# A change to a kernel

A Trainium2 kernel in raw Bass. Each change is traced through the code before it is run; then its result is given, and at the end why.

## The inputs

From the reference program:

~~~python
kernel_name = 'mk_conv_preact_d2_conv_nhwc512_r2_5e03ec'
_drawn_inputs = setup_inputs
def setup_inputs(seed: int=0):
    np.random.seed(seed)
    _w = jnp.asarray
    def _rec_inputs():
        import jax
        import jax.numpy as jnp
        _gk = jax.random.key(seed)
        x = -0.0003929 + 0.9999 * jax.random.normal(jax.random.fold_in(_gk, 1), (8, 32, 32, 256), jnp.float32)
        return x
    x = _rec_inputs()
    def _L0_conv_setup():
        import jax, jax.numpy as jnp
        import numpy as np
        DIM = 256
        NUM_HEADS = 8
        B, NW, W = (8, 32, 32)
        key = jax.random.key(seed)
        k1, k2, k3 = jax.random.split(key, 3)
        x = jax.random.normal(k1, (B, NW, W, DIM), dtype=jnp.float32)
        w_qkv = jax.random.normal(k2, (DIM, 3 * DIM), dtype=jnp.float32) * DIM ** (-0.5)
        w_proj = jax.random.normal(k3, (DIM, DIM), dtype=jnp.float32) * DIM ** (-0.5)
        b_proj = jnp.zeros((DIM,), dtype=jnp.float32)
        return {'x': x, 'w_qkv': w_qkv, 'w_proj': w_proj, 'b_proj': b_proj}
    _L0_conv_all = _L0_conv_setup()
    _L0_conv_in = {k: v for k, v in _L0_conv_all.items() if k in ('w_qkv', 'w_proj', 'b_proj')}
    del _L0_conv_all
    def _L1_conv_setup():
        import jax, jax.numpy as jnp
        import numpy as np
        key = jax.random.key(seed)
        k1, k2, k3, k4, k5 = jax.random.split(key, 5)
        B, H, W, C = (4, 32, 32, 256)
        ratio = 8
        d = C // ratio
        x = jax.random.normal(k1, (B, H, W, C), dtype=jnp.float32)
        Wq = jax.random.normal(k2, (C, d), dtype=jnp.float32) * np.sqrt(2.0 / C)
        Wk = jax.random.normal(k3, (C, d), dtype=jnp.float32) * np.sqrt(2.0 / C)
        Wv = jax.random.normal(k4, (C, C), dtype=jnp.float32) * np.sqrt(2.0 / C)
        gamma = jax.random.normal(k5, (1,), dtype=jnp.float32)
        return {'x': x, 'Wq': Wq, 'Wk': Wk, 'Wv': Wv, 'gamma': gamma}
    _L1_conv_all = _L1_conv_setup()
    _L1_conv_in = {k: v for k, v in _L1_conv_all.items() if k in ('Wq', 'Wk', 'Wv', 'gamma')}
    del _L1_conv_all
    return {'x': x, 'L0_conv_w_qkv': _L0_conv_in['w_qkv'], 'L0_conv_w_proj': _L0_conv_in['w_proj'], 'L0_conv_b_proj': _L0_conv_in['b_proj'], 'L1_conv_Wq': _L1_conv_in['Wq'], 'L1_conv_Wk': _L1_conv_in['Wk'], 'L1_conv_Wv': _L1_conv_in['Wv'], 'L1_conv_gamma': _L1_conv_in['gamma']}
def setup_inputs(seed=0):
    import zlib
    import numpy as np
    out = dict(_drawn_inputs(seed))
    spreads = {'L0_conv_b_proj': (0.0, 0.1)}
    factors = {}
    for name, (base, spread) in spreads.items():
        noise = np.random.default_rng([zlib.crc32(name.encode()), seed]).standard_normal(out[name].shape)
        drawn = base * np.exp(spread * noise) if base else spread * noise
        out[name] = jnp.asarray(drawn.astype(out[name].dtype))
    for name, factor in factors.items():
        out[name] = (out[name] * factor).astype(out[name].dtype)
    return out
~~~

## The kernel

This version passes the check below. Parts that the changes do not touch are left out, as marked.

~~~python
import concourse.bass as bass
from concourse import mybir
from contextlib import ExitStack
F32 = mybir.dt.float32
F16 = mybir.dt.float16
ALU = mybir.AluOpType
ACT = mybir.ActivationFunctionType
X = mybir.AxisListType.X
P = 128
IMAGES, TOKENS, CH = 8, 1024, 256
TILES = TOKENS // P
CT = CH // P
CHUNK = 512
CHUNKS = TOKENS // CHUNK
TPC = CHUNK // P
# ... lines 16 to 21 stand in the diff
ROW_SCALE = 2.0 ** 15
def nth(b, per, n):
    return b * per + n
def build(nc, x, w_qkv, w_proj, b_proj, wq1, wk1, wv1, gamma, ident_d, group_d, masks_d, out):
    x_v = x.rearrange("b (t y) w c -> b t (y w) c", t=TILES)
    out_v = out.rearrange("b (t y) w c -> b t (y w) c", t=TILES)
    with ExitStack() as ctx:
        def sb(name, shape, dt=F32):
            return ctx.enter_context(nc.sbuf_tensor(name, shape, dt))
# ... lines 31 to 37 stand in the diff
        wqkv_h, wqkv_l = sb("wqkv_h", [P, CT, 3 * CH], F16), sb("wqkv_l", [P, CT, 3 * CH], F16)
        wp_h, wp_l = sb("wp_h", [P, CT, CH], F16), sb("wp_l", [P, CT, CH], F16)
        wqk1_h, wqk1_l = sb("wqk1_h", [P, CT, P], F16), sb("wqk1_l", [P, CT, P], F16)
        wv1_h, wv1_l = sb("wv1_h", [P, CT, CH], F16), sb("wv1_l", [P, CT, CH], F16)
# ... lines 42 to 55 stand in the diff
        a_xT = sb("a_xT", [P, CT, TOKENS])
        a_nh, a_nl = sb("a_nh", [P, CT, TOKENS], F16), sb("a_nl", [P, CT, TOKENS], F16)
        qkT = sb("qkT", [P, 4, TOKENS])
        v_tok = sb("v_tok", [P, TILES, CH])
        before_turn = sb("before_turn", [P, CHUNKS * TPC * CH])
        s32 = before_turn[:].rearrange("p (c n) -> p c n", c=CHUNKS)
        o_src = before_turn[:].bitcast(F16).rearrange("p (u s l g n) -> p u s l g n", u=2, s=4, l=2, g=2)
        turned = sb("turned", [P, CHUNKS * TPC * CH])
        pT = turned[:].rearrange("p (c n) -> p c n", c=CHUNKS)
        o_dst = turned[:].bitcast(F16).rearrange("p (r u l g n) -> p r u l g n", r=4, u=2, l=2, g=2)
        diag = sb("diag", [P, 2, 4, TOKENS])
# ... lines 67 to 72 stand in the diff
        y_part = qk_h[:].bitcast(F32).rearrange("p (u n) -> p u n", u=2)
        qk_hl = sb("qk_hl", [P, TOKENS], F16)
        q_stack = sb("q_stack", [P, TOKENS], F16)
        k_stack = sb("k_stack", [P, TOKENS], F16)
        v_h, v_l = sb("v_h", [P, TILES, VCOL], F16), sb("v_l", [P, TILES, VCOL], F16)
        max_neg = sb("max_neg", [P, TILES])
        max_hl = sb("max_hl", [P, TILES, 2], F16)
        ident_h = sb("ident_h", [P, P], F16)
        e32 = sb("e32", [P, 2, TOKENS])
# ... lines 82 to 90 stand in the diff
        wqk1_f = stage[:, 2048:2304].rearrange("p (a n) -> p a n", a=CT)
        wv1_f = stage[:, 2304:2816].rearrange("p (a n) -> p a n", a=CT)
        scaled = [(wqkv_f, wqkv_h[:], wqkv_l[:], 0), (wp_f, wp_h[:], wp_l[:], 1),
                  (wqk1_f[:, :, 0:64], wqk1_h[:, :, 0:64], wqk1_l[:, :, 0:64], 2),
                  (wqk1_f[:, :, 64:128], wqk1_h[:, :, 64:128], wqk1_l[:, :, 64:128], 3), (wv1_f, wv1_h[:], wv1_l[:], 4)]
        pa = ctx.enter_context(nc.psum_tensor("pa", [P, 4, CHUNK], F32))
# ... lines 97 to 103 stand in the diff
        s_wmax = sem("s_wmax")
        s_wmaxT = sem("s_wmaxT")
        s_diag = sem("s_diag")
        s_unit_ps = sem("s_unit_ps")
        s_unit = sem("s_unit")
# ... lines 109 to 112 left out
        a_load = [sem(f"a_load{c}") for c in range(CHUNKS)]
# ... lines 114 to 122 left out
        a_kd = [sem(f"a_kd{c}") for c in range(CHUNKS)]
# ... lines 124 to 131 left out
        a_pd = [sem(f"a_pd{c}") for c in range(CHUNKS)]
# ... lines 133 to 156 left out
        b_part = sem("b_part")
        b_y = sem("b_y")
        b_out = [sem(f"b_out{j}") for j in range(4)]
        n_ = {k: {e: sem(f"{k}n_{e}") for e in (
            "tr",
# ... lines 162 to 176 stand in the diff
        )} for k in "ab"}
        bufs = {"a": dict(src=xin, xT=a_xT, nh=a_nh, nl=a_nl, **norm["a"], **{"s_" + k: v for k, v in n_["a"].items()}),
                "b": dict(src=x1, xT=b_xT, nh=b_nh, nl=b_nl, **norm["b"], **{"s_" + k: v for k, v in n_["b"].items()})}
        def after(eng, s, value):
            if not (isinstance(value, int) and value <= 0):
# ... lines 182 to 192 left out
                peeled(first, i)
                peeled(second, i)
        def image(b, n):
            return isinstance(b, int) and b == n
        def turn_bank(k, b, j):
# ... lines 198 to 207 stand in the diff
            (lh, ll), (rh, rl) = lhs, rhs
            nc.tensor.matmul(out_ap, lh, rh, start=start, stop=False)
            nc.tensor.matmul(out_ap, lh, rl, start=False, stop=False)
            return nc.tensor.matmul(out_ap, ll, rh, start=False, stop=stop)
        def last_image(b):
# ... lines 213 to 215 left out
        def result_bank(b, it):
            if last_image(b):
                return pa[:, it, :] if it < 4 else pb[:, (it - 2) % 4, :]
            if next_to_last(b) and it < 4:
                return pa[:, it, :]
            return pb[:, 2 + it % 2, :]
        def out_banks(g):
            return pa[:, 2 * g:2 * g + 2, :].rearrange("p a (n i us) -> p (a n) us i", i=4, us=8)
        def out_parts(part, g):
            return o_src.rearrange("p u s l g (n i) -> p l g n (u s) i", i=4)[:, part, g]
        def store_pair(eng, b, j):
            dst = out_v[b] if isinstance(b, int) else out_v[bass.ds(b, 1)].rearrange("o t p c -> (o t) p c")
            eng.wait_ge(b_y, nth(b, 8, 2 * j + 2))
            eng.nop(nofuse=True)
            eng.dma_start(dst[2 * j:2 * j + 2].rearrange("t p c -> p t c"), y[:, 2 * j:2 * j + 2, :]).then_inc(b_out[j], 16)
        def k_spread(eng, b, c):
            eng.wait_ge(a_ke, nth(b, 4, 2 * c + 2))
            eng.nop(nofuse=True)
            after(eng, a_o, nth(b, 1, 0))
            eng.nop(nofuse=True)
# ... lines 236 to 239 left out
        def p_spread(eng, b, c, ws=range(4)):
            eng.wait_ge(a_pt, nth(b, 2, c + 1))
            eng.nop(nofuse=True)
            eng.wait_ge(a_s, nth(b, 2, 2))
            eng.nop(nofuse=True)
# ... lines 245 to 247 left out
        def a_regroup(eng, b, rs):
            eng.wait_ge(a_ol, nth(b, 2, 2))
            eng.nop(nofuse=True)
            after(eng, a_y, nth(b, 4, 0))
            eng.nop(nofuse=True)
# ... lines 253 to 257 left out
        def _(sp):
            sp.dma_start(ident[:], ident_d).then_inc(s_turn, 16)
            def load(b):
                for c in range(CHUNKS):
                    after(sp, n_["a"]["tr"], nth(b, 4, 0))
                    sp.nop(nofuse=True)
                    after(sp, a_xb, nth(b, 1, 0))
                    sp.nop(nofuse=True)
# ... lines 266 to 268 left out
            def b_stacks(b):
                sp.wait_ge(b_qkl, nth(b, 2, 2))
                sp.nop(nofuse=True)
                after(sp, b_st, nth(b, 8, 0))
                sp.nop(nofuse=True)
# ... lines 274 to 297 left out
            sp.nop(nofuse=True)
# ... lines 299 to 312 left out
        def _(pe):
            def transposes(k, b, jobs):
                u = bufs[k]
                for j in jobs:
                    c, ct = divmod(j, CT)
                    if k == "a":
                        pe.wait_ge(a_load[c], nth(b, 16, 16))
                        if image(b, 1):
# ... lines 321 to 323 left out
                    else:
                        pe.wait_ge(a_x1, nth(b, 4, 2 * (c + 1)))
                        if image(b, 0) and j < 2:
                            pe.wait_ge(a_x1, 3 + j)
                        elif j < 2:
                            after(pe, b_vl, nth(b, 4, j - 1))
                        else:
                            pe.wait_ge(u["s_xt"], nth(b, 4, j - 1))
                    for t in range(TPC):
# ... lines 333 to 346 stand in the diff
                    last = split3(out_ap, (wh[:, ct, cols], wl[:, ct, cols]), (nh[:, ct, tok], nl[:, ct, tok]),
                                  start=(ct == 0), stop=(ct == CT - 1))
                return last
            def project(out_ap, lhs, wh, wl, cols):
                for ct in range(CT):
                    last = split3(out_ap, (lhs[0][:, ct], lhs[1][:, ct]), (wh[:, ct, cols], wl[:, ct, cols]),
                                  start=(ct == 0), stop=(ct == CT - 1))
                return last
            def a_project_qk(b, c, ds):
                for d in ds:
                    pe.wait_ge(n_["a"]["nl"], nth(b, 4, 2 * c + 2))
                    if c == 0 and image(b, 1):
                        pe.wait_ge(a_sub, 1 + d // 2)
                    elif c == 0:
                        after(pe, a_ol, nth(b, 2, 0))
                    elif d < 2:
                        pe.wait_ge(a_qe, nth(b, 4, d + 1))
                    elif isinstance(b, int) and b < 2:
# ... lines 365 to 367 left out
                    project_T(pa[:, d, :], wqkv_h, wqkv_l, slice(d * P, (d + 1) * P), c, a_nh, a_nl).then_inc(a_qk, 1)
            def a_project_v(b, js):
                for j in js:
                    if image(b, 0) and j < 2:
                        pe.wait_ge(n_["a"]["xt"], 4 + j + 1)
                    elif j < 2:
                        after(pe, b_exp, nth(b, 8, -8))
                    else:
                        pe.wait_ge(a_ve, nth(b, 4, j - 1))
                    for t in range(2):
                        tok = slice((2 * j + t) * P, (2 * j + t + 1) * P)
                        last = project(pb[:, j % 2, t * CH:(t + 1) * CH], (a_nh[:, :, tok], a_nl[:, :, tok]),
                                       wqkv_h, wqkv_l, slice(2 * CH, 3 * CH))
                    last.then_inc(a_v, 1)
            def a_scores(b):
                pe.wait_ge(a_qe, nth(b, 4, 4))
                pe.nop(nofuse=True)
                if image(b, 1):
                    pe.wait_ge(a_ol, nth(b, 2, 0))
                    pe.nop(nofuse=True)
                for c in range(CHUNKS):
                    pe.wait_ge(a_kd[c], nth(b, 64, 64))
                    pe.nop(nofuse=True)
                for t in range(TILES):
                    for g in range(2):
                        for w in range(4):
                            n = t * 4 + w
                            tok = slice(n * WIN, (n + 1) * WIN)
                            col = (2 * (t % 2) + g) * P
                            last = nc.tensor.matmul(pa[32 * w:32 * w + 32, t // 2, col:col + P].rearrange("p (r k) -> p r k", r=4),
# ... lines 398 to 400 left out
            def a_output(b, b_next, c):
                if c == 0:
                    pe.wait_ge(a_sub, nth(b, 2, 2))
                    pe.nop(nofuse=True)
                    if image(b, 0):
                        pe.wait_ge(a_qe, nth(b, 4, 8))
                        pe.nop(nofuse=True)
                        pe.wait_ge(a_ke, nth(b, 4, 8))
                        pe.nop(nofuse=True)
# ... lines 410 to 418 stand in the diff
                    for g in range(2):
                        for r in range(4):
                            h = 4 * g + r
                            blk = ((t % TPC) * HEADS + h) * WIN
                            col = (t % TPC) * P
                            last = nc.tensor.matmul(pa[32 * r:32 * r + 32, 2 * g + c, col:col + P].rearrange("p (w q) -> p w q", w=4),
                                                    v_tok[:, t, h * DH:(h + 1) * DH], diag[:, c, :, blk:blk + WIN], start=True, stop=True)
                if c == CHUNKS - 1:
                    last.then_inc(a_o, 1)
            def a_projection(b, b_next, js):
                for j in js:
# ... lines 430 to 432 left out
                    elif b_next and not image(b, 0):
# ... lines 434 to 439 left out
            def b_project_qk(b, b_next, c):
                pe.wait_ge(n_["b"]["nl"], nth(b, 4, 2 * c + 2))
                if b_next:
# ... lines 443 to 445 left out
                project_T(pb[:, c, :], wqk1_h, wqk1_l, slice(0, P), c, b_nh, b_nl).then_inc(b_qk, 1)
            def b_project_v(b, js):
                for j in js:
                    if j < 2:
                        after(pe, b_part, nth(b, 8, j - 1))
                    else:
                        pe.wait_ge(b_vl, nth(b, 4, j - 1))
                    for t in range(2):
                        tok = slice((2 * j + t) * P, (2 * j + t + 1) * P)
                        last = project(pb[:, 2 + j % 2, t * CH:(t + 1) * CH], (b_nh[:, :, tok], b_nl[:, :, tok]), wv1_h, wv1_l, slice(0, CH))
                    last.then_inc(b_v, 1)
            def b_energy(b, it, b_next):
# ... lines 458 to 462 left out
                for c in range(CHUNKS):
                    last = nc.tensor.matmul(pb[:, c, :], k_stack[0:96, it * P:(it + 1) * P],
                                            q_stack[0:96, c * CHUNK:(c + 1) * CHUNK], start=True, stop=True)
                last.then_inc(b_s, 1)
            def b_max_rows(b):
                pe.wait_ge(b_mxl, nth(b, 1, 1))
                for it in range(TILES):
                    last = nc.tensor.matmul(pb[96:98, it // TPC, (it % TPC) * P:(it % TPC + 1) * P],
                                            max_hl[:, it, :], ident_h[:], start=True, stop=True)
                last.then_inc(b_row, 1)
            def b_energy_T(b, jt):
# ... lines 474 to 477 left out
                for c in range(CHUNKS):
                    last = nc.tensor.matmul(pb[:, c, :], q_stack[0:98, jt * P:(jt + 1) * P],
                                            k_stack[0:98, c * CHUNK:(c + 1) * CHUNK], start=True, stop=True)
                last.then_inc(b_st, 1)
            def b_output(b, it, b_next, jts=range(TILES)):
# ... lines 483 to 486 left out
                elif next_to_last(b) and it < 4:
                    pe.wait_ge(b_el, nth(b, 8, jts[-1] + 1))
                elif next_to_last(b):
                    if it >= 6:
                        pe.wait_ge(b_part, nth(b, 8, it - 1))
                elif jts[0] == 0:
# ... lines 493 to 503 left out
            def first(i, b, o, m, f):
# ... lines 505 to 508 left out
                    if o and b and not next_to_last(i - 1): b_output(i - 1, it, b, range(4, 8))
                    if f and it == 1: transposes("a", i + 2, range(4))
                    if b and it >= 1: b_energy(i, (0, 2, 3)[it - 1], m)
                for it in range(4, 8):
                    if o and last_image(i - 1):
                        if it >= 6: b_output(i - 1, it, b)
# ... lines 515 to 523 stand in the diff
                    if b and it < 7: b_energy(i, it, m)
            def outputs_behind(b, jts, its=range(6)):
                for jt in jts:
                    if jt == 0:
                        pe.wait_ge(b_vl, nth(b, 4, 4))
                        pe.wait_ge(a_ol, nth(IMAGES, 2, 0))
                    for it in its:
                        b_output(b, it, False, (jt,))
            def second(i, b, o, m, f):
                if b and not image(i, 0): b_project_v(i, (0,))
                if b: b_max_rows(i)
                if b and not image(i, 0): b_project_v(i, (1,))
                if b: b_energy_T(i, 0)
                if b and not image(i, 0): b_project_v(i, (2,))
# ... lines 538 to 540 left out
                if b and not f: b_project_v(i, (3,))
# ... lines 542 to 548 left out
                if b and f and not image(i, 0): b_project_v(i, (3,))
# ... lines 550 to 560 left out
                if m: transposes("b", i + 1, (0, 1))
                if m: a_projection(i + 1, f, (3,))
                if b: b_energy_T(i, 7)
                if last_image(i): outputs_behind(i, range(4, 8))
                if f: a_project_qk(i + 2, 1, (2,))
                if f: a_project_qk(i + 2, 1, (3,))
# ... lines 567 to 575 stand in the diff
                    if next_to_last(i) and j == 2: outputs_behind(i, range(2, 8), (2, 3))
                if f: a_scores(i + 2)
                for c in range(CHUNKS):
# ... lines 579 to 600 stand in the diff
            a_output(0, True, 0)
            a_output(0, True, 1)
            a_project_v(1, range(4))
            a_scores(1)
# ... lines 605 to 621 stand in the diff
            for it in (5, 6):
                b_energy(0, it, True)
            a_output(1, True, 1)
            b_energy(0, 7, True)
            all_steps(pe, first, second)
        @block.scalar
        def _(act):
            def copy_T(k, b, jobs):
                u = bufs[k]
                for j in jobs:
                    c, ct = divmod(j, CT)
                    act.wait_ge(u["s_tr"], nth(b, 4, j + 1))
                    if j == 0:
                        after(act, u["s_nl"], nth(b, 4, 0))
# ... lines 636 to 642 stand in the diff
                    for ct in range(CT):
# ... lines 644 to 652 stand in the diff
                    after(act, a_s, nth(b, 2, 0))
                    nc.scalar.activation(qkT[:, d, c * CHUNK:(c + 1) * CHUNK], pa[:, d, :], ACT.Copy, scale=f_q[:, 0:1]).then_inc(a_qe, 1)
            def a_copy_v(b, js):
                for j in js:
                    act.wait_ge(a_v, nth(b, 4, j + 1))
                    after(act, a_o, nth(b, 1, 0))
                    nc.scalar.activation(v_tok[:, 2 * j:2 * j + 2, :].rearrange("p t n -> p (t n)"), pb[:, j % 2, :], ACT.Copy).then_inc(a_ve, 1)
# ... lines 660 to 668 left out
            def b_qk_high(b):
                for c in range(CHUNKS):
                    act.wait_ge(b_qk, nth(b, 2, c + 1))
                    after(act, b_y, nth(b, 8, -8))
                    nc.scalar.activation(qk_h[:, c * CHUNK:(c + 1) * CHUNK], pb[:, c, :], ACT.Copy).then_inc(b_qkh, 1)
            def b_v_high(b, js):
                for j in js:
                    act.wait_ge(b_v, nth(b, 4, j + 1))
                    after(act, b_pv, nth(b, 8, 0))
                    nc.scalar.activation(v_h[:, 2 * j:2 * j + 2, 0:CH], pb[:, 2 + j % 2, :].rearrange("p (t n) -> p t n", t=2), ACT.Copy).then_inc(b_vh, 1)
            def b_rows_in(b):
                act.wait_ge(b_row, nth(b, 1, 1))
                nc.scalar.activation(k_stack[96:98, :], pb[96:98, 0:2, :].rearrange("p a n -> p (a n)"), ACT.Copy).then_inc(b_rows, 1)
            def b_exponential(b, jt):
                act.wait_ge(b_st, nth(b, 8, jt + 1))
                after(act, b_el, nth(b, 8, jt - 1))
                src = pb[:, 0:2, :].rearrange("p a n -> p (a n)")
                if jt not in DVE_HIGH:
                    nc.scalar.activation(e_h[:, jt, :], src, ACT.Exp, scale=f_energy[:, 0:1])
                nc.scalar.activation(e32[:, jt % 2, :], src, ACT.Exp, scale=f_energy[:, 0:1]).then_inc(b_exp, 1)
            def b_scaled(b, it):
# ... lines 690 to 692 left out
                elif not last_image(b):
                    act.wait_ge(b_qkl, nth(b, 2, 4))
                nc.scalar.activation(y_part[:, it % 2, :], result_bank(b, it)[:, 0:CH], ACT.Copy, scale=y_fac[:, it:it + 1]).then_inc(b_part, 1)
# ... lines 696 to 707 left out
            def second(i, b, o, m, f):
                if b and not image(i, 0): b_v_high(i, (0,))
                if b: b_rows_in(i)
                if b and not image(i, 0): b_v_high(i, (1,))
# ... lines 712 to 714 left out
                if b and not image(i, 0): b_v_high(i, (2,) if f else (2, 3))
# ... lines 716 to 719 left out
                if b and f and not image(i, 0): b_v_high(i, (3,))
# ... lines 721 to 725 left out
                if m: copy_T("b", i + 1, (2, 3))
                if f: a_copy_v(i + 2, (0, 1, 2))
                if m: normalise("b", i + 1, (0,))
                if f: a_copy_v(i + 2, (3,))
                if m: normalise("b", i + 1, (1,))
# ... lines 731 to 737 stand in the diff
            act.dma_start(gam[:], gamma.rearrange("(o n) -> o n", o=1).broadcast_to([P, 1])).then_inc(s_const, 16)
            act.dma_start(wv1_f, wv1.rearrange("(a p) n -> p a n", p=P)).then_inc(s_wv1, 16)
            def weights_high(ns):
                for n in ns:
                    w, h, l, u = scaled[n]
                    nc.scalar.activation(h, w, ACT.Copy, scale=unit_inv[:, u:u + 1]).then_inc(s_high, 1)
# ... lines 744 to 778 left out
        def _(dve):
            def stats(k, b, chunks=range(CHUNKS)):
                u = bufs[k]
                for c in chunks:
                    for ct in range(CT):
                        dve.wait_ge(u["s_xt"], nth(b, 4, c * CT + ct + 1))
                        nc.vector.bn_stats(u["st"][:, ct, c, :], u["xT"][:, ct, c * CHUNK:(c + 1) * CHUNK]).then_inc(u["s_bn"], 1)
                if chunks[-1] != CHUNKS - 1:
                    return
# ... lines 788 to 808 stand in the diff
                        j = c * CT + ct
                        cols = slice(c * CHUNK, (c + 1) * CHUNK)
                        dve.wait_ge(n_["b"]["xn"], nth(b, 4, j + 1))
                        after(dve, b_v, nth(b, 4, 0))
                        nc.vector.tensor_copy(b_nh[:, ct, cols], b_xT[:, ct, cols]).then_inc(n_["b"]["nh"], 1)
                        dve.wait_ge(n_["b"]["nh"], nth(b, 4, j + 1))
                        nc.vector.tensor_tensor(b_nl[:, ct, cols], b_xT[:, ct, cols], b_nh[:, ct, cols], ALU.subtract).then_inc(n_["b"]["nl"], 1)
            def a_copy_k(b, c):
                for d in range(2, 4):
                    dve.wait_ge(a_qk, nth(b, 8, 4 * c + d + 1))
                    after(dve, a_s, nth(b, 2, 0))
                    nc.vector.tensor_copy(qkT[:, d, c * CHUNK:(c + 1) * CHUNK], pa[:, d, :]).then_inc(a_ke, 1)
            def a_maximum(b, c):
                dve.wait_ge(a_s, nth(b, 2, c + 1))
                s = pa[:, 2 * c:2 * c + 2, :].rearrange("p a (n k) -> p (a n) k", k=WIN)
                nc.vector.tensor_reduce(a_rmax[:, c, :], s, X, ALU.max).then_inc(a_max, 1)
# ... lines 825 to 827 left out
                nc.vector.tensor_tensor(s32[:, c, :].rearrange("p (n k) -> p n k", k=WIN), s,
                                        a_rmax[:, c, :].unsqueeze(2).broadcast_to([P, 32, WIN]), ALU.subtract).then_inc(a_sub, 1)
            def a_row_sum(b, c):
                dve.wait_ge(a_exp, nth(b, 2, c + 1))
                nc.vector.tensor_reduce(a_rsum[:, c, :], s32[:, c, :].rearrange("p (n k) -> p n k", k=WIN), X, ALU.add).then_inc(a_sum, 1)
# ... lines 833 to 841 left out
            def a_residual(b, js):
                dve.wait_ge(a_xb, nth(b, 1, 1))
                after(dve, n_["b"]["tr"], nth(b, 4, 0))
                for j in js:
                    after(dve, b_copy, nth(b, 4, j - 3))
                    dve.wait_ge(a_y, nth(b, 4, j + 1))
                    nc.vector.scalar_tensor_tensor(x1[:, 2 * j:2 * j + 2, :].rearrange("p t n -> p (t n)"), proj_bank(b, j), f_proj[:, 0:1],
                                                   xb[:, 2 * j:2 * j + 2, :].rearrange("p t n -> p (t n)"), ALU.mult, ALU.add).then_inc(a_x1, 1)
            def b_qk_low(b):
                after(dve, b_stack, nth(b, 64, 0))
                for c in range(CHUNKS):
                    dve.wait_ge(b_qkh, nth(b, 2, c + 1))
                    cols = slice(c * CHUNK, (c + 1) * CHUNK)
                    nc.vector.scalar_tensor_tensor(qk_hl[:, cols], qk_h[:, cols], masks[:, 0:1], pb[:, c, :],
                                                   ALU.mult, ALU.add).then_inc(b_qkl, 1)
            def b_v_low(b, js):
                for j in js:
                    dve.wait_ge(b_vh, nth(b, 4, j + 1))
                    nc.vector.tensor_tensor(v_l[:, 2 * j:2 * j + 2, 0:CH], pb[:, 2 + j % 2, :].rearrange("p (t n) -> p t n", t=2),
                                            v_h[:, 2 * j:2 * j + 2, 0:CH], ALU.subtract).then_inc(b_vl, 1)
            def b_maximum(b, it):
                dve.wait_ge(b_s, nth(b, 8, it + 1))
                nc.vector.tensor_reduce(max_neg[:, it:it + 1], pb[:, 0:2, :].rearrange("p a n -> p (a n)"),
                                        X, ALU.max, negate=True).then_inc(b_max, 1)
            def b_max_split(b):
                dve.wait_ge(b_max, nth(b, 8, 8))
                nc.vector.tensor_scalar(max_hl[:, :, 0], max_neg[:], 1.0 / ROW_SCALE, None, ALU.mult).then_inc(b_mxh, 1)
                dve.wait_ge(b_mxh, nth(b, 1, 1))
                nc.vector.scalar_tensor_tensor(max_hl[:, :, 1], max_neg[:], 1.0 / ROW_SCALE, max_hl[:, :, 0],
                                               ALU.mult, ALU.subtract).then_inc(b_mxl, 1)
# ... lines 872 to 877 left out
            def b_factor(b, it):
# ... lines 879 to 881 left out
                nc.vector.tensor_tensor(y_fac[:, it:it + 1], y_inv[:, it:it + 1], f_out[:, 0:1], ALU.mult).then_inc(b_yfac, 1)
            def first(i, b, o, m, f):
# ... lines 884 to 894 left out
                if o: b_factor(i - 1, 4 if early else 2)
                if m: a_transpose(i + 1, 0)
                if b: b_maximum(i, 2)
                if f: stats("a", i + 2, (0,))
                if b: b_maximum(i, 3)
# ... lines 900 to 906 stand in the diff
                if b: b_maximum(i, 5)
                if o: b_factor(i - 1, 6 if early else 5)
                if b: b_maximum(i, 6)
                if o and not early: b_factor(i - 1, 6)
                if b: b_maximum(i, 7)
                if b: b_max_split(i)
                if o: b_factor(i - 1, 7)
            def second(i, b, o, m, f):
                if m: a_out_low(i + 1, 0)
                if b and not image(i, 0): b_v_low(i, (0,))
                if m: a_out_low(i + 1, 1)
                if b and not image(i, 0): b_v_low(i, (1,))
                if b: b_exp_low(i, 0)
                if b and not image(i, 0): b_v_low(i, (2,))
# ... lines 921 to 926 left out
                if b and f and not image(i, 0): b_v_low(i, (3,))
                if m: a_residual(i + 1, (0,))
                if b: b_exp_low(i, 5)
                if m: a_residual(i + 1, (1, 2))
                if b: b_exp_low(i, 6)
                if m: a_residual(i + 1, (3,))
# ... lines 933 to 939 stand in the diff
                if f: a_maximum(i + 2, 0)
                if m: b_qk_low(i + 1)
            chain = [0]
            def link(ins):
                chain[0] += 1
                ins.then_inc(s_chain, 1)
                dve.wait_ge(s_chain, chain[0])
            def weight_maximum(ns):
                for n, w, landed, count in ((0, wqkv_f, s_wqkv, 16), (1, wp_f, s_wp, 16), (2, wqk1_f[:, :, 0:32], s_wqk1, 64),
                                            (3, wqk1_f[:, :, 64:96], s_wqk1, 64), (4, wv1_f, s_wv1, 16))[ns]:
# ... lines 950 to 957 stand in the diff
            dve.wait_ge(s_turn, 16)
            nc.vector.tensor_copy(ident_h[:], ident[:]).then_inc(s_ident, 1)
            dve.wait_ge(s_const, 32)
# ... lines 961 to 967 stand in the diff
            nc.vector.reciprocal(unit_inv[:], unit[:]).then_inc(s_unit, 1)
            link(nc.vector.scalar_tensor_tensor(f_q[:], unit[:, 0:1], DH ** -0.5, unit[:, 0:1], ALU.mult, ALU.mult))
            link(nc.vector.tensor_tensor(f_proj[:], unit[:, 0:1], unit[:, 1:2], ALU.mult))
            link(nc.vector.tensor_tensor(f_energy[:], unit[:, 2:3], unit[:, 3:4], ALU.mult))
            link(nc.vector.tensor_tensor(f_out[:], unit[:, 4:5], gam[:], ALU.mult))
            def weights_low(ns):
                for n in ns:
                    w, h, l, u = scaled[n]
                    dve.wait_ge(s_high, n + 1)
                    nc.vector.scalar_tensor_tensor(l, w, unit_inv[:, u:u + 1], h, ALU.mult, ALU.subtract).then_inc(s_ready, 1)
# ... lines 978 to 984 stand in the diff
            a_maximum(0, 0)
            a_maximum(0, 1)
            a_row_sum(0, 0)
            a_row_sum(0, 1)
            a_copy_k(1, 0)
            a_transpose(0, 0)
            a_transpose(0, 1)
            a_copy_k(1, 1)
            a_out_low(0, 0)
            a_out_low(0, 1)
# ... lines 995 to 1001 stand in the diff
            b_norm_split(0)
# ... lines 1003 to 1009 stand in the diff
            b_maximum(0, 0)
            a_transpose(1, 0)
            b_maximum(0, 1)
            a_transpose(1, 1)
            for it in range(2, 8):
                b_maximum(0, it)
            b_max_split(0)
            all_steps(dve, first, second)
        @block.gpsimd
        def _(pool):
# ... lines 1020 to 1028 stand in the diff
                        j = c * CT + ct
                        cols = slice(c * CHUNK, (c + 1) * CHUNK)
                        pool.wait_ge(n_["a"]["nh"], nth(b, 4, j + 1))
                        pool.nop(nofuse=True)
                        pool.wait_ge(n_["a"]["xn"], nth(b, 4, j + 1))
                        pool.nop(nofuse=True)
                        nc.gpsimd.tensor_tensor(a_nl[:, ct, cols], a_xT[:, ct, cols], a_nh[:, ct, cols], ALU.subtract).then_inc(n_["a"]["nl"], 1)
            def add_bias(b):
                for c in range(CHUNKS):
                    pool.wait_ge(a_load[c], nth(b, 16, 16))
                after(pool, a_x1, nth(b, 4, 0))
                nc.gpsimd.tensor_tensor(xb[:], xin[:], bias[:].unsqueeze(1).broadcast_to([P, TILES, CH]), ALU.add).then_inc(a_xb, 1)
            def a_probabilities(b, c):
                pool.wait_ge(a_inv, nth(b, 2, c + 1))
                v = s32[:, c, :].rearrange("p (n k) -> p n k", k=WIN)
                nc.gpsimd.tensor_tensor(v, v, a_rinv[:, c, :].unsqueeze(2).broadcast_to([P, 32, WIN]), ALU.mult).then_inc(a_prob, 1)
            def b_keep(b, j):
                pool.wait_ge(a_x1, nth(b, 4, j + 1))
                after(pool, b_out[j], nth(b, 16, 0))
                pool.nop(nofuse=True)
                nc.gpsimd.tensor_copy(y[:, 2 * j:2 * j + 2, :], x1[:, 2 * j:2 * j + 2, :]).then_inc(b_copy, 1)
            def b_add(b, it):
                pool.wait_ge(b_copy, nth(b, 4, it // 2 + 1))
                pool.nop(nofuse=True)
                pool.wait_ge(b_part, nth(b, 8, it + 1))
                pool.nop(nofuse=True)
                nc.gpsimd.tensor_tensor(y[:, it, :], y_part[:, it % 2, :], y[:, it, :], ALU.add).then_inc(b_y, 1)
# ... lines 1056 to 1073 left out
            nc.gpsimd.memset(minus_half[:], -0.5).then_inc(s_pool, 1)
# ... lines 1075 to 1079 left out
            a_norm_low(0, range(CHUNKS))
            pool.wait_ge(n_["a"]["nl"], 4)
# ... lines 1082 to 1088 left out
            a_norm_low(1, range(CHUNKS))
# ... lines 1090 to 1093 left out
            pool.wait_ge(n_["b"]["nl"], 4)
            pool.nop(nofuse=True)
# ... lines 1096 to 1098 left out
            a_norm_low(2, range(CHUNKS))
# ... lines 1100 to 1103 left out
def kernel(**inputs):
# ... lines 1105 to 1112 left out
    arrays["in_group"] = _np.kron(_np.eye(P // GROUP), _np.full((GROUP, GROUP), 1.0 / GROUP)).astype(_np.float32)
# ... lines 1114 to 1122 left out
~~~

## The check

Each version is built for the chip and then run in the instruction-level simulator with its race detector on. The run must end, and the outputs must be finite and agree with the reference within bounds. A version can fail by a data race, a semaphore race, a deadlock, NaN or inf, wrong values, a read of memory that it has not written, or a refusal by the build. The simulator fills memory that was never written with NaN and refuses most reads of bytes that still belong to an earlier tile.

## Change 1, to the kernel above

~~~diff
--- before.py
+++ after.py
@@ -16,6 +16,7 @@
 HEADS, DH = 8, 32
 WIN = 32
 GROUP = 8
+GPB = WIN // GROUP
 DVE_HIGH = (1, 3, 4)
 VCOL = CH + 2
 EPS = 1e-5
@@ -31,7 +32,6 @@
         def sem(name):
             return ctx.enter_context(nc.semaphore(name))
         ident = sb("ident", [P, P])
-        group_avg = sb("group_avg", [P, P])
         masks = sb("masks", [P, 2])
         bias = sb("bias", [P, CH])
         gam = sb("gam", [P, 1])
@@ -42,14 +42,13 @@
         wmax = sb("wmax", [P, 5])
         wmax_all = sb("wmax_all", [5, 1])
         wmax_diag = sb("wmax_diag", [5, 5])
-        ones5 = sb("ones5", [5, P])
         unit = sb("unit", [P, 5])
         unit_inv = sb("unit_inv", [P, 5])
         f_q = sb("f_q", [P, 1])
         f_proj = sb("f_proj", [P, 1])
         f_energy = sb("f_energy", [P, 1])
         f_out = sb("f_out", [P, 1])
-        minus_half = sb("minus_half", [P, CT])
+        minus_half = sb("minus_half", [P, GPB])
         xin = sb("xin", [P, TILES, CH])
         xb = sb("xb", [P, TILES, CH])
         x1 = sb("x1", [P, TILES, CH])
@@ -67,6 +66,7 @@
         a_rmax, a_rsum = sb("a_rmax", [P, CHUNKS, 32]), sb("a_rsum", [P, CHUNKS, 32])
         a_rinv = sb("a_rinv", [P, CHUNKS, 32])
         y = sb("y", [P, TILES, CH])
+        ones5 = y[0:5, 0, 0:P]
         b_nh, b_nl = sb("b_nh", [P, CT, TOKENS], F16), sb("b_nl", [P, CT, TOKENS], F16)
         b_xT = sb("b_xT", [P, CT, TOKENS])
         qk_h = sb("qk_h", [P, TOKENS], F16)
@@ -82,9 +82,10 @@
         e_h, e_l = sb("e_h", [P, TILES, TOKENS], F16), sb("e_l", [P, TILES, TOKENS], F16)
         y_inv = sb("y_inv", [P, TILES])
         y_fac = sb("y_fac", [P, TILES])
-        norm = {k: dict(st=sb(k + "st", [P, CT, CHUNKS, 6]), mv=sb(k + "mv", [P, CT, 2]),
-                        gm=sb(k + "gm", [P, CT]), d=sb(k + "d", [P, CT]), e=sb(k + "e", [P, CT]),
-                        ve=sb(k + "ve", [P, CT]), r=sb(k + "r", [P, CT]), nb=sb(k + "nb", [P, CT])) for k in "ab"}
+        norm = {k: dict(st=sb(k + "st", [P, CT, CHUNKS, 6]), mv=sb(k + "mv", [P, 2, WIN]), rn=sb(k + "rn", [P, 2, WIN]),
+                        gs=sb(k + "gs", [P, GPB]), vs=sb(k + "vs", [P, GPB]), ve=sb(k + "ve", [P, GPB]), rg=sb(k + "rg", [P, GPB])) for k in "ab"}
+        gn_T = sb("gn_T", [P, 2, WIN])
+        gn_d = sb("gn_d", [P, WIN])
         stage = e_l[:].rearrange("p t n -> p (t n)").bitcast(F32)
         wqkv_f = stage[:, 0:1536].rearrange("p (a n) -> p a n", a=CT)
         wp_f = stage[:, 1536:2048].rearrange("p (a n) -> p a n", a=CT)
@@ -97,7 +98,7 @@
         pb = ctx.enter_context(nc.psum_tensor("pb", [P, 4, CHUNK], F32))
         s_const = sem("s_const")
         s_turn = sem("s_turn")
-        s_group = sem("s_group")
+        s_zero = sem("s_zero")
         s_bias = sem("s_bias")
         s_wqkv, s_wp, s_wqk1, s_wv1 = sem("s_wqkv"), sem("s_wp"), sem("s_wqk1"), sem("s_wv1")
         s_ident = sem("s_ident")
@@ -162,15 +163,17 @@
             "xt",
             "bn",
             "mv",
-            "gm",
-            "gmc",
+            "mvT",
+            "gs",
             "dev",
             "sq",
             "var",
-            "gv",
+            "vs",
             "ve",
             "r",
-            "nb",
+            "rT",
+            "nbT",
+            "rn",
             "xn",
             "nh",
             "nl",
@@ -198,10 +201,6 @@
             if k == "a":
                 return pb[:, j, :] if image(b, 1) else pa[:, j, :]
             return pb[:, 2 + j % 2, :]
-        def group_bank(k, b, which):
-            if k == "b":
-                return pb[:, 2 + which, 0:CT]
-            return pb[:, 2 + which, 384:384 + CT] if image(b, 1) else pa[:, 1 + 2 * which, 384:384 + CT]
         def proj_bank(b, j):
             return pb[:, 2 + j % 2, :] if image(b, 0) else pa[:, 2 + j % 2, :]
         def split3(out_ap, lhs, rhs, start=True, stop=True):
@@ -333,14 +332,6 @@
                         last = nc.tensor.transpose(turn_bank(k, b, j)[:, t * P:(t + 1) * P],
                                                    u["src"][:, c * TPC + t, ct * P:(ct + 1) * P], ident[:])
                     last.then_inc(u["s_tr"], 1)
-            def group_mean(k, b):
-                u = bufs[k]
-                pe.wait_ge(u["s_mv"], nth(b, 2, 2))
-                nc.tensor.matmul(group_bank(k, b, 0), group_avg[:], u["mv"][:, :, 0], start=True, stop=True).then_inc(u["s_gm"], 1)
-            def group_var(k, b):
-                u = bufs[k]
-                pe.wait_ge(u["s_var"], nth(b, 1, 1))
-                nc.tensor.matmul(group_bank(k, b, 1), group_avg[:], u["e"][:], start=True, stop=True).then_inc(u["s_gv"], 1)
             def project_T(out_ap, wh, wl, cols, c, nh, nl):
                 tok = slice(c * CHUNK, (c + 1) * CHUNK)
                 for ct in range(CT):
@@ -410,9 +401,6 @@
                     elif b_next:
                         pe.wait_ge(n_["a"]["xt"], nth(b, 4, 8))
                         pe.nop(nofuse=True)
-                elif b_next and not image(b, 0):
-                    pe.wait_ge(n_["a"]["ve"], nth(b, 1, 2))
-                    pe.nop(nofuse=True)
                 pe.wait_ge(a_pd[c], nth(b, 64, 64))
                 pe.nop(nofuse=True)
                 for t in range(c * TPC, (c + 1) * TPC):
@@ -515,9 +503,7 @@
                         continue
                     if next_to_last(i - 1): b_output(i - 1, 4 + it // 2, b, range(it % 2 * 4, it % 2 * 4 + 4))
                     elif o: b_output(i - 1, it, b, range(0, 4))
-                    if f and it == 5: group_mean("a", i + 2)
                     if m and it == 5: a_output(i + 1, f, 0)
-                    if f and it == 5: group_var("a", i + 2)
                     if m and it == 6: a_output(i + 1, f, 1)
                     if b and it == 7: b_energy(i, it, m)
                     if o and not next_to_last(i - 1): b_output(i - 1, it, b, range(4, 8))
@@ -567,9 +553,7 @@
                 if m: transposes("b", i + 1, (2, 3))
                 for j in range(4):
                     if next_to_last(i) and j == 0: outputs_behind(i, (4, 5, 6), (0, 1))
-                    if m and j == 2: group_var("b", i + 1)
                     if f: a_project_v(i + 2, (j,))
-                    if m and j == 0: group_mean("b", i + 1)
                     if next_to_last(i) and j == 0:
                         outputs_behind(i, (7,), (0, 1))
                         outputs_behind(i, (0, 1), (2, 3))
@@ -579,22 +563,16 @@
                     if m: b_project_qk(i + 1, f, c)
             pe.wait_ge(s_turn, 16)
             transposes("a", 0, range(4))
-            pe.wait_ge(s_group, 16)
-            group_mean("a", 0)
-            group_var("a", 0)
             pe.wait_ge(s_wmax, 1)
             nc.tensor.transpose(pb[0:5, 0, 0:P], wmax[:], ident[:]).then_inc(s_wmaxT, 1)
             pe.wait_ge(s_diag, 1)
-            nc.tensor.matmul(pb[:, 1, 0:5], ones5[:], wmax_diag[:], start=True, stop=True).then_inc(s_unit_ps, 1)
+            nc.tensor.matmul(pb[:, 1, 0:5], ones5, wmax_diag[:], start=True, stop=True).then_inc(s_unit_ps, 1)
             transposes("a", 1, range(4))
             pe.wait_ge(s_ready, 1)
             a_project_qk(0, 0, range(4))
             a_project_qk(0, 1, (0, 1))
-            group_mean("a", 1)
             a_project_qk(0, 1, (2, 3))
-            a_project_v(0, (0,))
-            group_var("a", 1)
-            a_project_v(0, (1, 2, 3))
+            a_project_v(0, range(4))
             a_scores(0)
             a_project_qk(1, 0, range(4))
             a_project_qk(1, 1, range(4))
@@ -605,17 +583,12 @@
             pe.wait_ge(s_ready, 5)
             a_projection(0, True, range(4))
             transposes("b", 0, range(4))
-            group_mean("b", 0)
-            group_var("b", 0)
             pe.wait_ge(s_pool, 6)
             pe.wait_ge(s_ident, 1)
             for c in range(CHUNKS):
                 b_project_qk(0, True, c)
             transposes("a", 2, range(4))
-            b_project_v(0, (0, 1))
-            group_mean("a", 2)
-            b_project_v(0, (2, 3))
-            group_var("a", 2)
+            b_project_v(0, range(4))
             for it in range(5):
                 b_energy(0, it, True)
             a_output(1, True, 0)
@@ -636,7 +609,7 @@
                     nc.scalar.activation(u["xT"][:, ct, c * CHUNK:(c + 1) * CHUNK], turn_bank(k, b, j), ACT.Copy).then_inc(u["s_xt"], 1)
             def normalise(k, b, chunks=range(CHUNKS)):
                 u = bufs[k]
-                act.wait_ge(u["s_nb"], nth(b, 1, 1))
+                act.wait_ge(u["s_rn"], nth(b, 1, 1))
                 for c in chunks:
                     if k == "a":
                         after(act, a_v, nth(b, 4, 2 * c - 2))
@@ -644,9 +617,9 @@
                         v = u["xT"][:, ct, c * CHUNK:(c + 1) * CHUNK]
                         if k == "a":
                             nc.scalar.activation(u["nh"][:, ct, c * CHUNK:(c + 1) * CHUNK], v, ACT.Identity,
-                                                 scale=u["r"][:, ct:ct + 1], bias=u["nb"][:, ct:ct + 1]).then_inc(u["s_nh"], 1)
+                                                 scale=u["rn"][:, 0, ct:ct + 1], bias=u["rn"][:, 1, ct:ct + 1]).then_inc(u["s_nh"], 1)
                         nc.scalar.activation(v, v, ACT.Identity,
-                                             scale=u["r"][:, ct:ct + 1], bias=u["nb"][:, ct:ct + 1]).then_inc(u["s_xn"], 1)
+                                             scale=u["rn"][:, 0, ct:ct + 1], bias=u["rn"][:, 1, ct:ct + 1]).then_inc(u["s_xn"], 1)
             def a_copy_q(b, c):
                 for d in range(2):
                     act.wait_ge(a_qk, nth(b, 8, 4 * c + d + 1))
@@ -731,7 +704,6 @@
                 if m: b_qk_high(i + 1)
                 if f: a_exponential(i + 2, 0)
             act.dma_start(xin[:, TPC:, :], x_v[0, TPC:].rearrange("t p c -> p t c")).then_inc(a_load[1], 16)
-            act.dma_start(group_avg[:], group_d).then_inc(s_group, 16)
             act.dma_start(bias[:], b_proj.rearrange("(o n) -> o n", o=1).broadcast_to([P, CH])).then_inc(s_bias, 16)
             act.dma_start(wqkv_f, w_qkv.rearrange("(a p) n -> p a n", p=P)).then_inc(s_wqkv, 16)
             act.dma_start(masks[:], masks_d).then_inc(s_const, 16)
@@ -788,21 +760,37 @@
                 dve.wait_ge(u["s_bn"], nth(b, 4, 4))
                 dve.nop(nofuse=True)
                 for ct in range(CT):
-                    nc.vector.bn_aggr(u["mv"][:, ct, :], u["st"][:, ct].rearrange("p c s -> p (c s)")).then_inc(u["s_mv"], 1)
-            def group_mean(k, b):
+                    nc.vector.bn_aggr(u["mv"][:, :, ct], u["st"][:, ct].rearrange("p c s -> p (c s)")).then_inc(u["s_mv"], 1)
+            def groups(t):
+                return t.rearrange("p (n k) -> p n k", k=GROUP)
+            def per_group(t):
+                return t.unsqueeze(2).broadcast_to([P, GPB, GROUP])
+            def group_var(k, b):
                 u = bufs[k]
-                dve.wait_ge(u["s_gm"], nth(b, 1, 1))
-                nc.vector.tensor_scalar(u["gm"][:], group_bank(k, b, 0), -1.0, None, ALU.mult).then_inc(u["s_gmc"], 1)
-                dve.wait_ge(u["s_gmc"], nth(b, 1, 1))
-                nc.vector.tensor_tensor(u["d"][:], u["mv"][:, :, 0], u["gm"][:], ALU.add).then_inc(u["s_dev"], 1)
+                dve.wait_ge(u["s_mv"], nth(b, 2, 2))
+                nc.vector.transpose(gn_T[:].rearrange("p s n -> p (s n)"), u["mv"][:].rearrange("p s n -> p (s n)")).then_inc(u["s_mvT"], 1)
+                dve.wait_ge(u["s_mvT"], nth(b, 1, 1))
+                nc.vector.tensor_reduce(u["gs"][:], groups(gn_T[:, 0, :]), X, ALU.add).then_inc(u["s_gs"], 1)
+                dve.wait_ge(u["s_gs"], nth(b, 1, 1))
+                nc.vector.scalar_tensor_tensor(groups(gn_d[:]), per_group(u["gs"][:]), -1.0 / GROUP, groups(gn_T[:, 0, :]),
+                                               ALU.mult, ALU.add).then_inc(u["s_dev"], 1)
                 dve.wait_ge(u["s_dev"], nth(b, 1, 1))
-                nc.vector.tensor_tensor(u["e"][:], u["d"][:], u["d"][:], ALU.mult).then_inc(u["s_sq"], 1)
+                nc.vector.tensor_tensor(gn_d[:], gn_d[:], gn_d[:], ALU.mult).then_inc(u["s_sq"], 1)
                 dve.wait_ge(u["s_sq"], nth(b, 1, 1))
-                nc.vector.tensor_tensor(u["e"][:], u["e"][:], u["mv"][:, :, 1], ALU.add).then_inc(u["s_var"], 1)
+                nc.vector.tensor_tensor(gn_d[:], gn_d[:], gn_T[:, 1, :], ALU.add).then_inc(u["s_var"], 1)
+                dve.wait_ge(u["s_var"], nth(b, 1, 1))
+                nc.vector.tensor_reduce(u["vs"][:], groups(gn_d[:]), X, ALU.add).then_inc(u["s_vs"], 1)
+                dve.wait_ge(u["s_vs"], nth(b, 1, 1))
+                nc.vector.tensor_scalar(u["ve"][:], u["vs"][:], 1.0 / GROUP, EPS, ALU.mult, ALU.add).then_inc(u["s_ve"], 1)
             def group_scale(k, b):
                 u = bufs[k]
-                dve.wait_ge(u["s_gv"], nth(b, 1, 1))
-                nc.vector.tensor_scalar(u["ve"][:], group_bank(k, b, 1), EPS, None, ALU.add).then_inc(u["s_ve"], 1)
+                dve.wait_ge(u["s_r"], nth(b, 1, 1))
+                nc.vector.tensor_copy(groups(gn_T[:, 0, :]), per_group(u["rg"][:])).then_inc(u["s_rT"], 1)
+                nc.vector.scalar_tensor_tensor(groups(gn_T[:, 1, :]), per_group(u["gs"][:]), -1.0 / GROUP, per_group(u["rg"][:]),
+                                               ALU.mult, ALU.mult).then_inc(u["s_nbT"], 1)
+                dve.wait_ge(u["s_nbT"], nth(b, 1, 1))
+                dve.wait_ge(u["s_rT"], nth(b, 1, 1))
+                nc.vector.transpose(u["rn"][:].rearrange("p s n -> p (s n)"), gn_T[:].rearrange("p s n -> p (s n)")).then_inc(u["s_rn"], 1)
             def b_norm_split(b):
                 for c in range(CHUNKS):
                     for ct in range(CT):
@@ -900,7 +888,7 @@
                 if o: b_factor(i - 1, 5 if early else 3)
                 if f: stats("a", i + 2, (1,))
                 if m: a_transpose(i + 1, 1)
-                if f: group_mean("a", i + 2)
+                if f: group_var("a", i + 2)
                 if o and not early: b_factor(i - 1, 4)
                 if b: b_maximum(i, 4)
                 if f: group_scale("a", i + 2)
@@ -933,7 +921,7 @@
                 if m: stats("b", i + 1, (0,))
                 if f: a_copy_k(i + 2, 1)
                 if m: stats("b", i + 1, (1,))
-                if m: group_mean("b", i + 1)
+                if m: group_var("b", i + 1)
                 if b: b_exp_low(i, 7)
                 if m: group_scale("b", i + 1)
                 if m: b_norm_split(i + 1)
@@ -950,8 +938,11 @@
                     dve.wait_ge(landed, count)
                     last = nc.vector.tensor_reduce(wmax[:, n:n + 1], w, mybir.AxisListType.XY, ALU.max, apply_absolute_value=True)
                 return last
+            for k in "ab":
+                nc.vector.memset(bufs[k]["mv"][:], 0.0).then_inc(s_zero, 1)
+            dve.wait_ge(s_zero, 2)
             stats("a", 0)
-            group_mean("a", 0)
+            group_var("a", 0)
             weight_maximum(slice(0, 1))
             group_scale("a", 0)
             weight_maximum(slice(1, 5)).then_inc(s_wmax, 1)
@@ -961,7 +952,7 @@
             dve.wait_ge(s_wmaxT, 1)
             link(nc.vector.tensor_reduce(wmax_all[:], pb[0:5, 0, 0:P], X, ALU.max))
             link(nc.vector.tensor_scalar(wmax_all[:], wmax_all[:], 1e-30, 2.0, ALU.max, ALU.mult))
-            link(nc.vector.memset(ones5[:], 1.0))
+            link(nc.vector.memset(ones5, 1.0))
             nc.vector.tensor_scalar(wmax_diag[:], ident[0:5, 0:5], wmax_all[:, 0:1], None, ALU.mult).then_inc(s_diag, 1)
             dve.wait_ge(s_unit_ps, 1)
             link(nc.vector.tensor_copy(unit[:], pb[:, 1, 0:5]))
@@ -978,7 +969,7 @@
             weights_low((0,))
             a_copy_k(0, 0)
             stats("a", 1)
-            group_mean("a", 1)
+            group_var("a", 1)
             a_copy_k(0, 1)
             group_scale("a", 1)
             weights_low(range(1, 5))
@@ -995,7 +986,7 @@
             a_maximum(1, 0)
             a_residual(0, range(4))
             stats("b", 0)
-            group_mean("b", 0)
+            group_var("b", 0)
             a_row_sum(1, 0)
             group_scale("b", 0)
             a_maximum(1, 1)
@@ -1003,7 +994,7 @@
             b_qk_low(0)
             stats("a", 2)
             b_v_low(0, (0, 1))
-            group_mean("a", 2)
+            group_var("a", 2)
             a_row_sum(1, 1)
             b_v_low(0, (2, 3))
             group_scale("a", 2)
@@ -1020,9 +1011,7 @@
             def rstd(k, b):
                 u = bufs[k]
                 pool.wait_ge(u["s_ve"], nth(b, 1, 1))
-                nc.gpsimd.tensor_tensor(u["r"][:], u["ve"][:], minus_half[:], ALU.pow).then_inc(u["s_r"], 1)
-                pool.wait_ge(u["s_r"], nth(b, 1, 1))
-                nc.gpsimd.tensor_tensor(u["nb"][:], u["gm"][:], u["r"][:], ALU.mult).then_inc(u["s_nb"], 1)
+                nc.gpsimd.tensor_tensor(u["rg"][:], u["ve"][:], minus_half[:], ALU.pow).then_inc(u["s_r"], 1)
             def a_norm_low(b, chunks):
                 for c in chunks:
                     for ct in range(CT):
~~~

### Trace

1. The hunks, in order.
 - `GPB = 4`. `group_avg` goes, `minus_half` grows to [P,4], and `ones5` becomes the view `y[0:5, 0, 0:P]`.
 - `norm` gets `mv` and `rn` [P,2,32] and `gs`, `vs`, `ve`, `rg` [P,4]. `gn_T` and `gn_d` are shared by a and b.
 - `s_group` becomes `s_zero`. Semaphores gm, gmc, gv and nb go; mvT, gs, vs, rT, nbT and rn come.
 - `group_bank` and the PE group matmuls go, with the `ve` wait in `a_output`.
 - ACT `normalise` waits `s_rn` and reads `rn`. The DMA of `group_avg` goes.
 - DVE gets new `group_var` and `group_scale`, and the `mv` memsets. Pool `rstd` keeps only the pow.

2. Do the statistics land in the right lanes? `bn_aggr` writes `mv[:, :, ct]`, columns ct and 32+ct. The transpose over [128,64] works in independent 32x32 blocks, as the Trainium skill's VectorE page says of the DVE path. So `gn_T[32q+ct, s, k] = mv[32q+k, s, ct]`. Partition 0 holds means of channels 0..31 of ct 0, partition 33 channels 32..63 of ct 1, partition 97 channels 96..127 of ct 1. `groups` cuts 32 columns into 4 runs of 8, the same groups as the host's `kron(eye(16), 1/8)`. The layout is right.

3. Arithmetic. `gs` is the sum of 8 means; `gn_d = -gs/8 + mean`, squared, plus the variance from `gn_T[:, 1]`; `vs` sums 8; `ve = vs/8 + EPS`; Pool gives `rg = ve^-0.5`. `group_scale` writes `rg` in half 0 and `-gs/8*rg` in half 1. The second transpose gives `rn[32q+k, 0, ct]` = r and `rn[..., 1, ct]` = -mean*r. ACT reads exactly those with Identity. The old `nb` was (-mean)*r, so the values agree.

4. Unused lanes: does NaN enter? Columns n=2..31 of `mv` are never written by `bn_aggr`. Both `mv` tensors are memset and `dve.wait_ge(s_zero, 2)` follows before `stats("a", 0)`. Unused partitions give gs=0, ve=EPS and rg about 316, finite. All of `gn_T`, `rg` and `gs` is written before the final transpose, and `minus_half` is filled by the printed memset of the whole tensor.

5. DVE read-after-write. The skill warns that DRAIN does not protect a same-engine read. Each step of `group_var` waits the preceding semaphore: mv (2 per image), mvT, gs, dev, sq, var, vs. In `group_scale`, s_r covers `rg`; the final transpose waits both nbT and rT. Image 0 thresholds are 1, image 7 thresholds 8, one increment per image; mv runs 2 to 16. These match.

6. Shared `gn_T`: can the next `group_var` overwrite it while the last transpose reads it? DVE does not wait `s_rn` itself. After `group_scale("a", i+2)` the next user is b's `group_var` in `second`, behind `a_copy_k(i+2, 1)`, which waits `a_qk`; that needs nl, then xn, then ACT past `s_rn`. After b's `group_scale` comes `b_norm_split`, waiting xn. In the prologue, a0 to a1 passes `a_copy_k(0,0)`; a1 to b0 passes `a_copy_k(1,0)`; b0 to a2 passes `b_norm_split(0)`. No a and b pair interleaves between a var and its scale. Ordered.

7. Reuse across images. `rn` is rewritten only after stats on the new `xT`, hence after `copy_T` job 0, which waits all of the previous nl and so xn. `ve` is rewritten after DVE waited s_r. `rg` is rewritten by Pool after the new s_ve, after rT and nbT were waited. `mv` and `gs` are past mvT and nbT.

8. Removed PE waits. The `ve` wait at c=1 guarded banks pa 1 and 3 while DVE read group results in columns 384 and up. Those reads are gone. The turn banks pa 0..3 are still guarded by xt (b,4,8) at c=0, and PE keeps program order. For image 1 the turn banks are pb 0..3; `a_project_v(0)` waits xt 5 and 6 for banks 0 and 1, and banks 2 and 3 are next used by `a_projection`, after nl of image 1. For b, banks 2 and 3 are next used after `b_project_qk` waits nl. Scores and projections into pa for image 0 wait nl, which lies after all turn copies. No bank loses its guard.

9. `ones5` in `y`: DVE memsets [5,128] with `link`, and s_diag then releases PE. The first other writer is Pool `b_keep`, after a_x1 of image 0, long after s_unit_ps. Operands start at partition 0, legal for the matmul.

10. SBUF, bytes per partition. ident, masks, bias, gam 1548; weights 11264; small ones 116; xin, xb, x1 24576; a_xT, a_nh, a_nl 16384; qkT 16384; v_tok 8192; before_turn and turned 16384; diag 32768; a_r* 768; y 8192; b_nh, b_nl, b_xT 16384; four f16 stacks 8192; v_h, v_l 8256; max_neg, max_hl, ident_h 320; e32 8192; e_h, e_l 32768; y_inv, y_fac 64; norm 1344; gn 384. The total is 212480. The 208 KiB limit is 212992, leaving 512. Rounding each small tensor to 32 bytes adds about 384, 212864, still under. It fits, narrowly.

11. Semaphores grow by 4 net, two each for a and b. The total cannot be formed from the printed lines, but the names seen are far below 256.

12. Does the new DVE wait on Pool (`s_r` in `group_scale`) close a cycle? Pool's `rstd` needs only s_ve, now issued in `group_var`, which waits nothing beyond DVE. Prologue image 0: Pool has constants ahead, and other lines that are left out. Image 1: `rstd` lies among lines between `wait nl 4` and `a_norm_low(1)`, left out; in the loop too Pool's order is left out. If Pool awaited a later DVE product before `rstd`, a hang would follow; no printed line shows that. Between `group_var` and `group_scale` DVE always has other work, which fits the intended order.

13. Legality. Broadcast inputs on DVE, fp32 transposes SBUF to SBUF with both dims multiples of 32, a strided `bn_aggr` output and Pool pow on SBUF break no rule shown. The riskiest new access is the transposed write of `gn_T`, shared by a and b, closed by the chain `a_copy_k` to a_qk to nl to xn to `s_rn`. The forecast is a pass, the residue being Pool's unseen order and the narrow SBUF margin.

Verdict before the run: it passes the check (chance of passing: 84 in 100).

### Result

The version was refused by the build.

~~~text
AssertionError: ran out of SBUF while allocating tensor gn_d (dt.float32[128, 32]); need 128B, have 96B (base=229248, top=229344)
  line 1109, in kernel: build(nc, *args, out)
  line 88, in build: gn_d = sb("gn_d", [P, WIN])
  line 31, in sb: return ctx.enter_context(nc.sbuf_tensor(name, shape, dt))
~~~

## Trying a fix

The message says that `gn_d` needs 128B while 96B lie between base=229248 and top=229344, so the build is 32 bytes short. Step 10 counted 512 spare bytes. The line that sets it off is `gn_d = sb("gn_d", [P, WIN])`, the last printed SBUF allocation; the larger `norm` entries and `gn_T` come before it. A repair has to free at least 32 bytes per partition. `gn_d` needs no storage of its own: its first writer reads `gn_T[:, 0, :]` element by element, and after that no line reads those means, because `gs` holds the sums. `group_scale` overwrites that half only after `vs` has been reduced. Making `gn_d` that half saves all 128 bytes and leaves every other tensor alone.

~~~diff
--- before.py
+++ after.py
@@ -86,5 +86,5 @@
                         gs=sb(k + "gs", [P, GPB]), vs=sb(k + "vs", [P, GPB]), ve=sb(k + "ve", [P, GPB]), rg=sb(k + "rg", [P, GPB])) for k in "ab"}
         gn_T = sb("gn_T", [P, 2, WIN])
-        gn_d = sb("gn_d", [P, WIN])
+        gn_d = gn_T[:, 0, :]
         stage = e_l[:].rearrange("p t n -> p (t n)").bitcast(F32)
         wqkv_f = stage[:, 0:1536].rearrange("p (a n) -> p a n", a=CT)
~~~

No allocation follows `gn_T`, so 96 bytes should remain. The in-place steps keep their waits: `s_gs` before the first overwrite, then `s_dev`, `s_sq`, `s_var` and `s_vs`, and `s_r` before `group_scale` writes the half again. Input and output of the deviation share identical addresses, as the squaring already does. Slicing a view with `[:]` should be accepted. Residual risk is a fault that the refusal hid, such as the unseen order on Pool or the strided `bn_aggr` output. Chance of passing: 84 in 100.

The patched version passed the check.

The run confirms that making `gn_d` a view of `gn_T[:, 0, :]` cures the refusal, and that the in-place steps pass the check; the patched version was not run on a chip. It shows neither the bytes left over nor how small tensors are rounded. The patch adds no wait and keeps the whole change; only the separate storage of `gn_d` is given up.

## Why change 1 failed

The deciding rule is that all tensors held at once must fit between the address where the builder starts and its top. The exact top comes from the message, whose base is the next free address at the time of the refusal. The Trainium skill's SBUF page gives only about 208 KiB as usable.

What protected the earlier kernel was slack. With each tensor rounded to 32 B (likely, not stated by the message), one `norm` set grows from 320 to 736 B. The two sets, `gn_T` and `gn_d`, less the 1024 B of `group_avg` and `ones5`, make a net growth of 192 B, against roughly 160 B of slack before the change.

On a chip. The build refuses this version, so no program exists and nothing reaches a chip.

The trace in hindsight. Step 10 went wrong: "The 208 KiB limit is 212992, leaving 512." Its tensor sum, 212480 B raw and 212864 B rounded, recounts correctly. The limit was the error: the skill's SBUF page gives it as approximate, and the step used it as exact to the byte.

Without `gn_d` the rounded sum is 212736 B. If the 32 B rounding holds, the base in the message implies 128 B in front of these tensors beyond the 16 KiB scratch, and the top lies 32 B under 224 KiB. The room is then 212832 B, which is less than the rounded sum.

The printed code showed a rounded margin of 128 B under an approximate limit, which called for a refusal to be weighed heavily. Step 13 instead named the shared `gn_T` as the riskiest access and left the SBUF margin as residue, and the pass forecast rested on this. The ordering, reuse and arithmetic in steps 2 to 9 hold; the patched version keeps those lines, with `gn_d` now lying in the first half of `gn_T`.

To carry over. When a change adds tensors to a nearly full SBUF, compute the rounded growth against the passing kernel, and treat a margin of a few hundred bytes under the approximate 208 KiB as undecided, because the builder's exact start address and top can consume it.
